# A change to a kernel

A Trainium2 kernel in raw Bass. Each change is traced through the code before it is run; then its result is given, and at the end why.

## The inputs

From the reference program:

~~~python
kernel_name = 'mk_dlrm_tower_d1_rec_r8_87a5d5'
~~~

The reference program's inputs, by name, type and shape:

~~~text
dense_ctx: float32 [2048, 16]
ids: int32 [2048, 32]
tbl_0: float32 [1250, 64]
tbl_1: float32 [1250, 64]
tbl_2: float32 [1250, 64]
tbl_3: float32 [12500, 64]
tbl_4: float32 [125000, 64]
tbl_5: float32 [1250, 64]
tbl_6: float32 [125000, 64]
tbl_7: float32 [1000, 64]
tbl_8: float32 [1000, 64]
tbl_9: float32 [1000, 64]
tbl_10: float32 [125000, 64]
tbl_11: float32 [1000, 64]
tbl_12: float32 [1000, 64]
tbl_13: float32 [1250, 64]
tbl_14: float32 [1250, 64]
tbl_15: float32 [1000, 64]
tbl_16: float32 [1250, 64]
tbl_17: float32 [1000, 64]
tbl_18: float32 [1000, 64]
tbl_19: float32 [12500, 64]
tbl_20: float32 [1000, 64]
tbl_21: float32 [1250, 64]
tbl_22: float32 [1000, 64]
tbl_23: float32 [1250, 64]
tbl_24: float32 [1000, 64]
tbl_25: float32 [1000, 64]
tbl_26: float32 [12500, 64]
tbl_27: float32 [1000, 64]
tbl_28: float32 [1000, 64]
tbl_29: float32 [1250, 64]
tbl_30: float32 [1250, 64]
tbl_31: float32 [1250, 64]
W_top1: float32 [512, 512]
b_top1: float32 [512]
W_top2: float32 [512, 256]
b_top2: float32 [256]
W_top3: float32 [256, 1]
~~~

## The kernel

This version passes the check below.

~~~python
from contextlib import ExitStack
from itertools import chain, islice
import concourse.bass as bass
from concourse import mybir
F32 = mybir.dt.float32
F32R = mybir.dt.float32r
F16 = mybir.dt.float16
I32 = mybir.dt.int32
ALU = mybir.AluOpType
ACT = mybir.ActivationFunctionType
BATCH, FIELDS, DIM, CTX = 2048, 32, 64, 16
P = 128
UNIT = 2 * P
UNITS = BATCH // UNIT
SELECTED = [7, 8, 9, 11, 12, 15, 17, 18, 20, 22, 24, 25]
GATHERED = [f for f in range(FIELDS) if f not in SELECTED]
N_SEL, N_GAT = len(SELECTED), len(GATHERED)
KROWS = 125
PARTS = 2
RING = 4
SEL_BANK = 2
STAGES = N_SEL // SEL_BANK
GAT_BANK = 4
Q = 4
CH = FIELDS // Q
ROUNDS = 2
PER_ROUND = 32 // ROUNDS
H1, H2 = 512, 256
J1, J2 = H1 // P, H2 // P
def grouped(fields, size):
    return [fields[i:i + size] for i in range(0, len(fields), size)]
def runs(fields):
    out, i = [], 0
    while i < len(fields):
        k = i + 1
        step = fields[k] - fields[i] if k < len(fields) else 1
        while k < len(fields) and fields[k] - fields[k - 1] == step:
            k += 1
        out.append((i, fields[i], step, k - i))
        i = k
    return out
SEL_GROUPS, GAT_GROUPS = grouped(SELECTED, SEL_BANK), grouped(GATHERED, GAT_BANK)
NS = len(SEL_GROUPS)
NG = len(GAT_GROUPS) + 1
GROUPS = NS + NG
AHEAD = RING // SEL_BANK
assert GROUPS % 2 == 0 or UNITS % 2 == 0
def pair_row(n, m):
    return n * (2 * FIELDS - 1 - n) // 2 + m - n - 1
W1_LOADS = 1 + sum(((n + 1) % CH > 0) + (-(-(n + 1) // CH) < Q) for n in range(FIELDS - 1))
def bank_of(b, g):
    return (b * GROUPS + g) % 2
def dlrm_tower_kernel(nc, dense_ctx, ids, tables, w1, b1, w2, b2, w3, out):
    chunks = [tables[f].shape[0] // KROWS for f in SELECTED]
    first_chunk = [sum(chunks[:i]) for i in range(N_SEL)]
    most = max(chunks)
    stage_chunks = [(first_chunk[SEL_BANK * g], sum(chunks[SEL_BANK * g:SEL_BANK * (g + 1)])) for g in range(STAGES)]
    with ExitStack() as ctx:
        def sb(name, shape, dt):
            return ctx.enter_context(nc.sbuf_tensor(name, shape, dt))
        def psum(name, shape, dt):
            return ctx.enter_context(nc.psum_tensor(name, shape, dt))
        def sem(name):
            return ctx.enter_context(nc.semaphore(name))
        ident = sb("ident", [P, P], F32)
        row_ids = {c: sb(f"row_ids{c}", [P, c], F32) for c in sorted(set(chunks))}
        ids_sel = sb("ids_sel", [P, BATCH // P, N_SEL], F32)
        ids_t = sb("ids_t", [N_SEL, BATCH], F16)
        ids_unit = [sb(f"ids_unit{b}", [P, 2, FIELDS], I32) for b in range(2)]
        ctx_unit = [sb(f"ctx_unit{b}", [P, 2, 32], F32) for b in range(2)]
        ids_wide = [sb(f"ids_wide{b}", [P, N_SEL, UNIT], F16) for b in range(2)]
        tabs = sb("tabs", [KROWS, sum(chunks), PARTS, DIM], F32R)
        onehot = [sb(f"onehot{r}", [KROWS, most, UNIT], F32R) for r in range(RING)]
        rows0 = sb("rows0", [P, N_GAT, 2, DIM], F32)
        rows1_prods = sb("rows1_prods", [P, N_GAT * 2 * DIM + CH * UNIT], F32)
        rows = [rows0[:], rows1_prods[:, 0:N_GAT * 2 * DIM].rearrange("p (k h d) -> p k h d", k=N_GAT, h=2)]
        prods = rows1_prods[:, N_GAT * 2 * DIM:].rearrange("p (c s) -> p c s", c=CH)
        moved = [sb(f"moved{b}", [P, SEL_BANK, P], F32) for b in range(2)]
        vecs = sb("vecs", [P, P, FIELDS], F32)
        prods_hi = sb("prods_hi", [P, CH, UNIT], F32R)
        prods_lo = sb("prods_lo", [P, CH, UNIT], F32R)
        w1_hi = sb("w1_hi", [P, CH, H1], F32R)
        w1_lo = sb("w1_lo", [P, CH, H1], F32R)
        w2_sb = sb("w2_sb", [P, J1, H2], F32)
        w3_sb = sb("w3_sb", [P, J2], F32)
        b1_sb = sb("b1_sb", [P, J1], F32)
        b2_sb = sb("b2_sb", [P, J2], F32)
        h1 = sb("h1", [P, J1, UNIT], F32)
        h2_ids = sb("h2_ids", [P, 4 * UNIT], F32)
        h2 = h2_ids[:, 0:J2 * UNIT].rearrange("p (j s) -> p j s", j=J2)
        ids_all = h2_ids[:, J2 * UNIT:].bitcast(I32).rearrange("p (t f) -> p t f", f=FIELDS)
        y = [sb(f"y{b}", [1, UNIT], F32) for b in range(2)]
        w1_stage = rows1_prods[:, 0:CH * H1].rearrange("p (c j) -> p c j", c=CH)
        stage = [h1[0:KROWS].rearrange("p j s -> p (j s)").rearrange("p (k d) -> p k d", d=DIM),
                 h2_ids[0:KROWS].rearrange("p (k d) -> p k d", d=DIM)]
        assert max(k for _, k in stage_chunks) * DIM <= J1 * UNIT
        vecs_ps = psum("vecs_ps", [P, 2, 512], F32)
        prods_ps = psum("prods_ps", [P, ROUNDS, 2, PER_ROUND, FIELDS], F32)
        h1_ps = psum("h1_ps", [P, J1, UNIT], F32)
        h2_ps = prods_ps[:, 0, 0, :, :].rearrange("p i m -> p (i m)").rearrange("p (j s) -> p j s", j=J2)
        y_ps = prods_ps[0:1, 0, 1, 0:UNIT // FIELDS, :].rearrange("p i m -> p (i m)")
        idt_ps = prods_ps[0:N_SEL].rearrange("p r h i m -> p (r h i m)")
        def sel_bank(bank):
            return vecs_ps[:, bank, :].rearrange("p (k h s) -> p k h s", k=SEL_BANK, h=2)
        def gat_bank(bank):
            return vecs_ps[:, bank, :].rearrange("p (k s) -> p k s", k=GAT_BANK)
        def of_round(t, r):
            return t.rearrange("p c (x i) -> p c x i", i=32)[:, :, :, PER_ROUND * r:PER_ROUND * (r + 1)]
        ids_scratch = nc.dram_tensor("ids_scratch", (N_SEL, BATCH), F16, kind="Internal").ap()
        ids_all_in = sem("ids_all_in")
        ids_in = [sem(f"ids_in{b}") for b in range(2)]
        ctx_in = [sem(f"ctx_in{b}") for b in range(2)]
        wide_in = [sem(f"wide_in{b}") for b in range(2)]
        stage_in = [sem(f"stage_in{b}") for b in range(2)]
        scratch_out = sem("scratch_out")
        w1_in = sem("w1_in")
        w_in = sem("w_in")
        rows_in = [sem(f"rows_in{b}") for b in range(2)]
        y_out = [sem(f"y_out{b}") for b in range(2)]
        ident_zero = sem("ident_zero")
        ident_ready = sem("ident_ready")
        row_ids_ready = sem("row_ids_ready")
        w1_zero = sem("w1_zero")
        ctx_zero = sem("ctx_zero")
        ids_float = sem("ids_float")
        ids_turned = sem("ids_turned")
        ids_t_ready = sem("ids_t_ready")
        tabs_hi_ready = sem("tabs_hi_ready")
        tabs_ready = sem("tabs_ready")
        w1_hi_ready = sem("w1_hi_ready")
        w1_ready = sem("w1_ready")
        onehot_ready = sem("onehot_ready")
        first_used = sem("first_used")
        group_full = sem("group_full")
        moved_ready = sem("moved_ready")
        sel_emptied = sem("sel_emptied")
        gat_emptied = sem("gat_emptied")
        gram_full = sem("gram_full")
        prods_step = sem("prods_step")
        hi_ready = sem("hi_ready")
        lo_ready = sem("lo_ready")
        h1_full = sem("h1_full")
        h1_ready = sem("h1_ready")
        h2_full = sem("h2_full")
        h2_ready = sem("h2_ready")
        y_full = sem("y_full")
        y_free = sem("y_free")
        y_ready = sem("y_ready")
        passed = {e: sem(f"passed_{e}") for e in ("pe", "pool", "sp")}
        block = ctx.enter_context(nc.Block())
        @block.sync
        def _(sp):
            def load_unit(n, b):
                sp.dma_start(ids_unit[b][:], ids[bass.ds(n * UNIT, UNIT), :].rearrange("(h p) f -> p h f", p=P))\
                  .then_inc(ids_in[b], 16)
                sp.dma_start(ctx_unit[b][:, :, 0:CTX],
                             dense_ctx[bass.ds(n * UNIT, UNIT), :].rearrange("(h p) f -> p h f", p=P))\
                  .then_inc(ctx_in[b], 16)
            def load_wide(n, b):
                sp.dma_start(ids_wide[b][:], ids_scratch[:, bass.ds(n * UNIT, UNIT)].partition_broadcast(P))\
                  .then_inc(wide_in[b], 16)
            def load_w1(n):
                q = (n + 1) // CH
                m = n + 1
                if m % CH:
                    sp.dma_start(w1_stage[32 * q + n:32 * q + n + 1, m - CH * q:CH, :],
                                 w1[pair_row(n, m):pair_row(n, m) + CH * (q + 1) - m, :]
                                 .rearrange("(a k) j -> a k j", a=1)).then_inc(w1_in, 16)
                    q += 1
                if q < Q:
                    m = CH * q
                    sp.dma_start(w1_stage[32 * q + n:P:32, :, :],
                                 w1[pair_row(n, m):pair_row(n, m) + CH * (Q - q), :]
                                 .rearrange("(q k) j -> q k j", k=CH)).then_inc(w1_in, 16)
            sp.sem_inc(y_free, 2)
            sp.dma_start(ids_all, ids.rearrange("(t p) f -> p t f", p=P)).then_inc(ids_all_in, 16)
            sp.wait_ge(ctx_zero, 2)
            load_unit(0, 0)
            sp.wait_ge(w1_zero, 1)
            sp.dma_start(w1_stage[0:CTX, 0, :], w1[FIELDS * (FIELDS - 1) // 2:, :]).then_inc(w1_in, 16)
            for n in range(FIELDS - 1):
                load_w1(n)
            sp.wait_ge(scratch_out, 16)
            load_wide(1, 1)
            load_unit(1, 1)
            sp.dma_start(b1_sb[:], b1.rearrange("(c p) -> p c", p=P), allow_slow_non_contiguous=True)\
              .then_inc(w_in, 16)
            sp.dma_start(b2_sb[:], b2.rearrange("(c p) -> p c", p=P), allow_slow_non_contiguous=True)\
              .then_inc(w_in, 16)
            sp.dma_start(w3_sb[:], w3.rearrange("(c p) a -> p (c a)", p=P), allow_slow_non_contiguous=True)\
              .then_inc(w_in, 16)
            sp.dma_start(w2_sb[:], w2.rearrange("(c p) j -> p c j", p=P)).then_inc(w_in, 16)
            def load_next(n, i, b):
                sp.wait_ge(rows_in[b], 16 * 2 * N_GAT * (i + 1))
                sp.sem_inc(passed["sp"], 1)
                sp.wait_ge(group_full, GROUPS * (n + 2))
                sp.sem_inc(passed["sp"], 1)
                load_unit(n + 2, b)
                sp.wait_ge(onehot_ready, N_SEL * (n + 1))
                sp.sem_inc(passed["sp"], 1)
                load_wide(n + 2, b)
            def store(n, i, b):
                sp.wait_ge(y_ready, n + 2)
                sp.sem_inc(passed["sp"], 1)
                sp.dma_start(out[bass.ds(n * UNIT, UNIT), :].rearrange("s a -> a s"), y[b][:]).then_inc(y_out[b], 16)
                sp.wait_ge(y_out[b], 16 * (i + 1))
                sp.sem_inc(y_free, 1)
            load_next(0, 0, 0)
            with sp.Fori(0, UNITS // 2 - 2) as i:
                load_next(2 * i + 1, i, 1)
                store(2 * i, i, 0)
                load_next(2 * i + 2, i + 1, 0)
                store(2 * i + 1, i, 1)
            load_next(UNITS - 3, UNITS // 2 - 2, 1)
            for n in range(UNITS - 4, UNITS):
                store(n, n // 2, n % 2)
        @block.gpsimd
        def _(pool):
            nc.gpsimd.memset(w1_stage, 0.0).then_inc(w1_zero, 1)
            nc.gpsimd.memset(ident[:], 0.0).then_inc(ident_zero, 1)
            pool.wait_ge(ident_zero, 1)
            nc.gpsimd.affine_select(out=ident[:], in_=ident[:], compare_op=ALU.not_equal, fill=1.0, base=0,
                                    pattern=[[-1, P]], channel_multiplier=1).then_inc(ident_ready, 1)
            for c, t in row_ids.items():
                nc.gpsimd.iota(t[:], pattern=[[1, c]], base=0, channel_multiplier=c,
                               allow_small_or_imprecise_dtypes=True).then_inc(row_ids_ready, 1)
            def gather(i, b):
                pool.wait_ge(ids_in[b], 16 * (i + 1))
                pool.wait_ge(gat_emptied, NG * (2 * i + b + 1))
                pool.sem_inc(passed["pool"], 1)
                for k, f in enumerate(GATHERED):
                    for h in range(2):
                        nc.gpsimd.indirect_dma_start(
                            out=rows[b][:, k, h, :], out_offset=None, in_=tables[f],
                            in_offset=bass.IndirectOffsetOnAxis(ap=ids_unit[b][:, h, f:f + 1], axis=0))\
                          .then_inc(rows_in[b], 16)
            gather(0, 0)
            pool.wait_ge(w1_ready, 1)
            gather(0, 1)
            with pool.Fori(1, UNITS // 2) as i:
                for b in range(2):
                    gather(i, b)
        @block.scalar
        def _(act):
            act.sem_inc(gat_emptied, 2 * NG)
            act.sem_inc(y_ready, 1)
            def gathered(n, b):
                for g, fields in enumerate(GAT_GROUPS):
                    act.wait_ge(group_full, GROUPS * (n + 1) + NS + g + 1)
                    bank = gat_bank(bank_of(b, NS + g))
                    for at, f, step_, count in runs(fields):
                        last = nc.scalar.copy(
                            vecs[:, :, f:f + step_ * (count - 1) + 1:step_].rearrange("p s f -> p f s"),
                            bank[:, at:at + count, :])
                    last.then_inc(gat_emptied, 1)
            def move(n, g, b):
                act.wait_ge(group_full, GROUPS * (n + 1) + g + 1)
                bank = bank_of(b, g)
                nc.scalar.copy(moved[bank][0:DIM], sel_bank(bank)[DIM:P, :, 0, :])
                nc.scalar.copy(moved[bank][DIM:P], sel_bank(bank)[0:DIM, :, 1, :]).then_inc(moved_ready, 1)
            def products(n, r, s):
                if s == 0:
                    act.wait_ge(gram_full, ROUNDS * n + r + 1)
                for q in range(Q):
                    c0 = 1 if q == 0 else 0
                    nc.scalar.copy(
                        of_round(prods[32 * q:32 * q + 32, c0:CH, :], r)
                        .rearrange("p c (h s) i -> p h s i c", h=2)[:, :, s],
                        prods_ps[32 * s:32 * s + 32, r, :, :, CH * q + c0:CH * q + CH])\
                      .then_inc(prods_step, 1)
            def high(n):
                act.wait_ge(prods_step, ROUNDS * Q * Q * (n + 1))
                nc.scalar.copy(prods_hi[:], prods).then_inc(hi_ready, 1)
            def layer1(n, half):
                act.wait_ge(h1_full, 2 * n + half + 1)
                for j in range(2 * half, 2 * half + 2):
                    nc.scalar.activation(h1[:, j, :], h1_ps[:, j, :], ACT.Relu, bias=b1_sb[:, j:j + 1])\
                      .then_inc(h1_ready, 1)
            def layers23(n, b):
                act.wait_ge(h2_full, n + 1)
                for j in range(J2):
                    nc.scalar.activation(h2[:, j, :], h2_ps[:, j, :], ACT.Relu, bias=b2_sb[:, j:j + 1])\
                      .then_inc(h2_ready, 1)
                act.wait_ge(y_full, n + 1)
                act.wait_ge(y_free, n + 1)
                nc.scalar.copy(y[b][:], y_ps).then_inc(y_ready, 1)
            def vectors(n, b):
                gathered(n, b)
                act.wait_ge(group_full, GROUPS * (n + 2))
                act.wait_ge(lo_ready, n + 1)
                bank = bank_of(b, GROUPS - 1)
                nc.scalar.copy(prods[0:32, 0, :], vecs_ps[0:32, bank, 0:UNIT]).then_inc(gat_emptied, 1)
            def step(n, b, before):
                vectors(n, b)
                for g in range(2):
                    move(n + 1, g, 1 - b)
                for r in range(ROUNDS):
                    for s in range(Q):
                        products(n, r, s)
                if before:
                    layer1(n - 1, 0)
                for g in range(2, NS - 2):
                    move(n + 1, g, 1 - b)
                if before:
                    layer1(n - 1, 1)
                high(n)
                for g in range(NS - 2, NS):
                    move(n + 1, g, 1 - b)
                if before:
                    layers23(n - 1, 1 - b)
            def load_stage(g):
                for k in range(SEL_BANK * g, SEL_BANK * (g + 1)):
                    at = first_chunk[k] - stage_chunks[g][0]
                    act.dma_start(stage[g % 2][:, at:at + chunks[k], :],
                                  tables[SELECTED[k]].rearrange("(p c) d -> p c d", c=chunks[k]))\
                       .then_inc(stage_in[g % 2], 16)
            def high_tables(g):
                act.wait_ge(stage_in[g % 2], 16 * SEL_BANK * (g // 2 + 1))
                c0, k = stage_chunks[g]
                nc.scalar.copy(tabs[:, c0:c0 + k, 0, :], stage[g % 2][:, 0:k, :]).then_inc(tabs_hi_ready, 1)
            load_stage(0)
            act.wait_ge(ids_float, 1)
            load_stage(1)
            act.wait_ge(ids_turned, 1)
            nc.scalar.copy(ids_t[:, BATCH // 2:], idt_ps[:, BATCH // 2:]).then_inc(ids_t_ready, 1)
            act.wait_ge(ids_t_ready, 2)
            act.dma_start(ids_scratch, ids_t[:]).then_inc(scratch_out, 16)
            for g in range(STAGES):
                high_tables(g)
                if g == 0:
                    act.wait_ge(scratch_out, 16)
                    act.dma_start(ids_wide[0][:], ids_scratch[:, 0:UNIT].partition_broadcast(P))\
                       .then_inc(wide_in[0], 16)
                if g >= 1 and g + 1 < STAGES:
                    act.wait_ge(tabs_ready, g)
                    load_stage(g + 1)
                if g >= STAGES // 2:
                    move(0, g - STAGES // 2, 0)
            act.wait_ge(w1_in, 16 * W1_LOADS)
            nc.scalar.copy(w1_hi[:], w1_stage).then_inc(w1_hi_ready, 1)
            act.wait_ge(w_in, 16 * 4)
            for g in range(STAGES - STAGES // 2, NS):
                move(0, g, 0)
            step(0, 0, False)
            with act.Fori(0, UNITS // 2 - 1) as i:
                step(2 * i + 1, 1, True)
                step(2 * i + 2, 0, True)
            for half in range(2):
                layer1(UNITS - 2, half)
            layers23(UNITS - 2, 0)
            vectors(UNITS - 1, 1)
            for r in range(ROUNDS):
                for s in range(Q):
                    products(UNITS - 1, r, s)
            high(UNITS - 1)
            for half in range(2):
                layer1(UNITS - 1, half)
            layers23(UNITS - 1, 1)
        @block.vector
        def _(dve):
            dve.sem_inc(lo_ready, 1)
            for b in range(2):
                nc.vector.memset(ctx_unit[b][:], 0.0).then_inc(ctx_zero, 1)
            dve.wait_ge(ids_all_in, 16)
            for at, f, step_, count in runs(SELECTED):
                last = nc.vector.tensor_copy(ids_sel[:, :, at:at + count],
                                             ids_all[:, :, f:f + step_ * (count - 1) + 1:step_])
            last.then_inc(ids_float, 1)
            def low_tables(g):
                c0, k = stage_chunks[g]
                dve.wait_ge(tabs_hi_ready, g + 1)
                nc.vector.tensor_tensor(tabs[:, c0:c0 + k, 1, :], stage[g % 2][:, 0:k, :],
                                        tabs[:, c0:c0 + k, 0, :].bitcast(F32), ALU.subtract).then_inc(tabs_ready, 1)
            def one_hot(n, k, b):
                before = k - RING if k >= RING else N_SEL - 1 - (N_SEL - 1 - k) % RING
                units, g = (n + 1 if k >= RING else n), before // SEL_BANK
                if before % SEL_BANK == 0:
                    dve.wait_ge(first_used, NS * units + g + 1)
                else:
                    dve.wait_ge(group_full, GROUPS * units + g + 1)
                for c in range(chunks[k]):
                    last = nc.vector.tensor_scalar(onehot[k % RING][:, c, :], ids_wide[b][0:KROWS, k, :],
                                                   row_ids[chunks[k]][0:KROWS, c:c + 1], None, ALU.is_equal)
                last.then_inc(onehot_ready, 1)
            def one_hots(n, ks, b):
                for k in ks:
                    one_hot(n, k, b)
            def add(n, g, b):
                dve.wait_ge(moved_ready, NS * n + g + 1)
                bank = bank_of(b, g)
                (_, f, step_, count), = runs(SEL_GROUPS[g])
                for h in range(2):
                    half = slice(DIM * h, DIM * h + DIM)
                    last = nc.vector.tensor_tensor(
                        vecs[half, :, f:f + step_ * (count - 1) + 1:step_].rearrange("p s f -> p f s"),
                        sel_bank(bank)[half, :, h, :], moved[bank][half], ALU.add)
                last.then_inc(sel_emptied, 1)
            def low(n):
                dve.wait_ge(hi_ready, n + 1)
                nc.vector.tensor_tensor(prods_lo[:], prods, prods_hi[:].bitcast(F32), ALU.subtract)\
                  .then_inc(lo_ready, 1)
            def pair(n, g, b):
                one_hots(n, range(SEL_BANK * g, SEL_BANK * (g + 1)), b)
            def step(n, i1, b):
                dve.wait_ge(wide_in[1 - b], 16 * (i1 + 1))
                for g in range(AHEAD):
                    pair(n + 1, g, 1 - b)
                for g in range(2):
                    pair(n + 1, g + AHEAD, 1 - b)
                dve.wait_ge(gram_full, ROUNDS * (n + 1))
                for g in range(2):
                    add(n + 1, g, 1 - b)
                for g in range(2, NS - AHEAD):
                    pair(n + 1, g + AHEAD, 1 - b)
                    add(n + 1, g, 1 - b)
                low(n)
                for g in range(NS - AHEAD, NS):
                    add(n + 1, g, 1 - b)
            dve.wait_ge(ids_turned, 1)
            nc.vector.tensor_copy(ids_t[:, 0:BATCH // 2], idt_ps[:, 0:BATCH // 2]).then_inc(ids_t_ready, 1)
            for g in range(2):
                low_tables(g)
            dve.wait_ge(row_ids_ready, len(row_ids))
            dve.wait_ge(wide_in[0], 16)
            for g in range(NS):
                pair(0, g, 0)
                if g + 2 < STAGES:
                    low_tables(g + 2)
                if g >= AHEAD:
                    add(0, g - AHEAD, 0)
                if g == NS - 2:
                    dve.wait_ge(w1_hi_ready, 1)
                    nc.vector.tensor_tensor(w1_lo[:], w1_stage, w1_hi[:].bitcast(F32), ALU.subtract)\
                      .then_inc(w1_ready, 1)
            for g in range(NS - AHEAD, NS):
                add(0, g, 0)
            step(0, 0, 0)
            with dve.Fori(0, UNITS // 2 - 1) as i:
                step(2 * i + 1, i + 1, 1)
                step(2 * i + 2, i + 1, 0)
            low(UNITS - 1)
        @block.tensor
        def _(pe):
            pe.sem_inc(first_used, NS)
            pe.sem_inc(group_full, GROUPS)
            def take(products, count=None):
                for _ in islice(products, count):
                    pass
            def select(n, groups, b):
                take(select_steps(n, groups, b))
            def select_steps(n, groups, b):
                for g in groups:
                    if g < 2:
                        pe.wait_ge(gat_emptied, NG * (n + 2) - 1 + g)
                    else:
                        pe.wait_ge(sel_emptied, NS * n + g - 1)
                    for at in range(SEL_BANK):
                        k = SEL_BANK * g + at
                        pe.wait_ge(onehot_ready, N_SEL * n + k + 1)
                        for c in range(chunks[k]):
                            last = nc.tensor.matmul(
                                vecs_ps[:, bank_of(b, g), UNIT * at:UNIT * (at + 1)],
                                tabs[:, first_chunk[k] + c, :, :].rearrange("p a d -> p (a d)"),
                                onehot[k % RING][:, c, :], start=(c == 0), stop=(c == chunks[k] - 1),
                                skip_group_check=True)
                            if c == chunks[k] - 1:
                                last.then_inc(first_used if at < SEL_BANK - 1 else group_full, 1)
                            yield
            def turn(n, i, b, between=(), each=0):
                pe.wait_ge(rows_in[b], 16 * 2 * N_GAT * (i + 1))
                for x in range(NG):
                    if x < 2:
                        pe.wait_ge(sel_emptied, NS * (n + 1) - 1 + x)
                    else:
                        pe.wait_ge(gat_emptied, NG * (n + 2) + x - 1)
                    bank = bank_of(b, NS + x)
                    if x == NG - 1:
                        pe.wait_ge(ctx_in[b], 16 * (i + 1))
                        for h in range(2):
                            last = nc.tensor.transpose(gat_bank(bank)[0:32, h, :], ctx_unit[b][:, h, :], ident[:])
                    else:
                        for at in range(len(GAT_GROUPS[x])):
                            last = nc.tensor.transpose(
                                gat_bank(bank)[:, at, :],
                                rows[b][:, GAT_BANK * x + at, :, :].rearrange("p h d -> p (h d)"), ident[:])
                    last.then_inc(group_full, 1)
                    take(between, each)
            def gram(n, r, outs=0, between=(), each=0):
                if r == 0:
                    pe.wait_ge(gat_emptied, NG * (n + 3))
                    pe.wait_ge(sel_emptied, NS * (n + 1))
                    if not isinstance(n, int) or n > 0:
                        pe.wait_ge(y_ready, outs)
                    pe.sem_inc(passed["pe"], 1)
                for i in range(PER_ROUND):
                    for h in range(2):
                        for s in range(Q):
                            v = vecs[DIM * h:DIM * h + DIM, 32 * s + PER_ROUND * r + i, :]
                            last = nc.tensor.matmul(prods_ps[32 * s:32 * s + 32, r, h, i, :], v, v, start=True, stop=True,
                                                    skip_group_check=True)
                    if i == PER_ROUND - 1:
                        last.then_inc(gram_full, 1)
                    take(between, each)
            def layer1(n, half):
                take(layer1_steps(n, half))
            def layer1_steps(n, half):
                if half == 0:
                    pe.wait_ge(lo_ready, n + 2)
                for j in range(2 * half, 2 * half + 2):
                    block_j = slice(P * j, P * j + P)
                    for c in range(CH):
                        terms = ((w1_hi, prods_hi), (w1_hi, prods_lo), (w1_lo, prods_hi))
                        for t, (w, z) in enumerate(terms):
                            last = nc.tensor.matmul(h1_ps[:, j, :], w[:, c, block_j], z[:, c, :],
                                                    start=(c == 0 and t == 0),
                                                    stop=(c == CH - 1 and t == len(terms) - 1))
                            if j == 2 * half + 1 and c == CH - 1 and t == len(terms) - 1:
                                last.then_inc(h1_full, 1)
                            yield
            def layers23(n, grams):
                pe.wait_ge(prods_step, Q * Q * (ROUNDS * grams - 1))
                for j in range(J1):
                    pe.wait_ge(h1_ready, J1 * n + j + 1)
                    for o in range(J2):
                        last = nc.tensor.matmul(h2_ps[:, o, :], w2_sb[:, j, P * o:P * o + P], h1[:, j, :],
                                                start=(j == 0 and o == 0), stop=(j == J1 - 1), skip_group_check=True)
                last.then_inc(h2_full, 1)
                for o in range(J2):
                    pe.wait_ge(h2_ready, J2 * n + o + 1)
                    last = nc.tensor.matmul(y_ps, w3_sb[:, o:o + 1], h2[:, o, :], start=(o == 0), stop=(o == J2 - 1))
                last.then_inc(y_full, 1)
            pe.wait_ge(ident_ready, 1)
            pe.wait_ge(ids_float, 1)
            for t in range(BATCH // P):
                last = nc.tensor.transpose(idt_ps[:, P * t:P * t + P], ids_sel[:, t, :], ident[:])
            last.then_inc(ids_turned, 1)
            for g in range(NS):
                pe.wait_ge(tabs_ready, g + 1)
                select(0, [g], 0)
            pe.wait_ge(ids_t_ready, 2)
            pe.wait_ge(w1_ready, 1)
            pe.wait_ge(w_in, 16 * 4)
            def step(n, i, b, before):
                layer = chain(*(layer1_steps(n - 1, half) for half in range(2))) if before else iter(())
                turn(n, i, b, layer, 4)
                first = select_steps(n + 1, range(2), 1 - b)
                gram(n, 0, n, first, 2)
                take(first)
                gram(n, 1, n, layer, 3)
                select(n + 1, range(2, NS - 2), 1 - b)
                take(layer)
                select(n + 1, range(NS - 2, NS), 1 - b)
                if before:
                    layers23(n - 1, n + 1)
            step(0, 0, 0, False)
            with pe.Fori(0, UNITS // 2 - 1) as i:
                step(2 * i + 1, i, 1, True)
                step(2 * i + 2, i + 1, 0, True)
            for half in range(2):
                layer1(UNITS - 2, half)
            layers23(UNITS - 2, UNITS - 1)
            turn(UNITS - 1, UNITS // 2 - 1, 1)
            for r in range(ROUNDS):
                gram(UNITS - 1, r, UNITS)
            for half in range(2):
                layer1(UNITS - 1, half)
            layers23(UNITS - 1, UNITS)
_INS = ["dense_ctx", "ids"] + [f"tbl_{f}" for f in range(FIELDS)] + ["W_top1", "b_top1", "W_top2", "b_top2", "W_top3"]
def kernel(**inputs):
    import numpy as _np
    import concourse.bacc as _bacc
    from concourse import mybir as _mybir
    from concourse.bass_utils import run_bass_kernel_spmd as _run
    nc = _bacc.Bacc("TRN2", target_bir_lowering=False, num_devices=1)
    arrays, args = {}, {}
    for name in _INS:
        a = _np.ascontiguousarray(inputs[name])
        arrays[f"in_{name}_dram"] = a
        args[name] = nc.dram_tensor(f"in_{name}_dram", a.shape, _mybir.dt.from_np(a.dtype), kind="ExternalInput").ap()
    out = nc.dram_tensor("out_0_dram", (BATCH, 1), _mybir.dt.float32, kind="ExternalOutput").ap()
    dlrm_tower_kernel(nc, args["dense_ctx"], args["ids"], [args[f"tbl_{f}"] for f in range(FIELDS)], args["W_top1"],
                      args["b_top1"], args["W_top2"], args["b_top2"], args["W_top3"], out)
    r = _run(nc, [arrays], core_ids=[0])
    return r.results[0]["out_0_dram"]
~~~

## The check

Each version is built for the chip and then run in the instruction-level simulator with its race detector on. The run must end, and the outputs must be finite and agree with the reference within bounds. A version can fail by a data race, a semaphore race, a deadlock, NaN or inf, wrong values, a read of memory that it has not written, or a refusal by the build. The simulator fills memory that was never written with NaN and refuses most reads of bytes that still belong to an earlier tile.

## Change 1, to the kernel above

~~~diff
--- before.py
+++ after.py
@@ -106,6 +106,11 @@
             return vecs_ps[:, bank, :].rearrange("p (k s) -> p k s", k=GAT_BANK)
         def of_round(t, r):
             return t.rearrange("p c (x i) -> p c x i", i=32)[:, :, :, PER_ROUND * r:PER_ROUND * (r + 1)]
+        def evacuate(copy, r, s, q):
+            c0 = 1 if q == 0 else 0
+            return copy(of_round(prods[32 * q:32 * q + 32, c0:CH, :], r)
+                        .rearrange("p c (h s) i -> p h s i c", h=2)[:, :, s],
+                        prods_ps[32 * s:32 * s + 32, r, :, :, CH * q + c0:CH * q + CH])
         ids_scratch = nc.dram_tensor("ids_scratch", (N_SEL, BATCH), F16, kind="Internal").ap()
         ids_all_in = sem("ids_all_in")
         ids_in = [sem(f"ids_in{b}") for b in range(2)]
@@ -137,6 +142,7 @@
         gat_emptied = sem("gat_emptied")
         gram_full = sem("gram_full")
         prods_step = sem("prods_step")
+        dve_step = sem("dve_step")
         hi_ready = sem("hi_ready")
         lo_ready = sem("lo_ready")
         h1_full = sem("h1_full")
@@ -262,12 +268,7 @@
                 if s == 0:
                     act.wait_ge(gram_full, ROUNDS * n + r + 1)
                 for q in range(Q):
-                    c0 = 1 if q == 0 else 0
-                    nc.scalar.copy(
-                        of_round(prods[32 * q:32 * q + 32, c0:CH, :], r)
-                        .rearrange("p c (h s) i -> p h s i c", h=2)[:, :, s],
-                        prods_ps[32 * s:32 * s + 32, r, :, :, CH * q + c0:CH * q + CH])\
-                      .then_inc(prods_step, 1)
+                    evacuate(nc.scalar.copy, r, s, q).then_inc(prods_step, 1)
             def high(n):
                 act.wait_ge(prods_step, ROUNDS * Q * Q * (n + 1))
                 nc.scalar.copy(prods_hi[:], prods).then_inc(hi_ready, 1)
@@ -345,14 +346,19 @@
             with act.Fori(0, UNITS // 2 - 1) as i:
                 step(2 * i + 1, 1, True)
                 step(2 * i + 2, 0, True)
-            for half in range(2):
-                layer1(UNITS - 2, half)
+            vectors(UNITS - 1, 1)
+            for s in range(Q):
+                products(UNITS - 1, 0, s)
+            layer1(UNITS - 2, 0)
+            act.wait_ge(prods_step, Q * Q * (ROUNDS * UNITS - 1))
+            nc.scalar.copy(of_round(prods_hi, 0), of_round(prods, 0)).then_inc(hi_ready, 1)
+            layer1(UNITS - 2, 1)
+            for s in range(Q // 2):
+                products(UNITS - 1, 1, s)
+            act.wait_ge(prods_step, Q * Q * (ROUNDS * UNITS - 1) + Q * Q // 2)
+            act.wait_ge(dve_step, Q * Q // 2)
+            nc.scalar.copy(of_round(prods_hi, 1), of_round(prods, 1)).then_inc(hi_ready, 1)
             layers23(UNITS - 2, 0)
-            vectors(UNITS - 1, 1)
-            for r in range(ROUNDS):
-                for s in range(Q):
-                    products(UNITS - 1, r, s)
-            high(UNITS - 1)
             for half in range(2):
                 layer1(UNITS - 1, half)
             layers23(UNITS - 1, 1)
@@ -438,7 +444,16 @@
             with dve.Fori(0, UNITS // 2 - 1) as i:
                 step(2 * i + 1, i + 1, 1)
                 step(2 * i + 2, i + 1, 0)
-            low(UNITS - 1)
+            dve.wait_ge(hi_ready, UNITS)
+            nc.vector.tensor_tensor(of_round(prods_lo, 0), of_round(prods, 0), of_round(prods_hi, 0).bitcast(F32),
+                                    ALU.subtract).then_inc(lo_ready, 1)
+            dve.wait_ge(gram_full, ROUNDS * UNITS)
+            for s in range(Q // 2, Q):
+                for q in range(Q):
+                    evacuate(nc.vector.tensor_copy, 1, s, q).then_inc(dve_step, 1)
+            dve.wait_ge(hi_ready, UNITS + 1)
+            nc.vector.tensor_tensor(of_round(prods_lo, 1), of_round(prods, 1), of_round(prods_hi, 1).bitcast(F32),
+                                    ALU.subtract).then_inc(lo_ready, 1)
         @block.tensor
         def _(pe):
             pe.sem_inc(first_used, NS)
@@ -446,8 +461,6 @@
             def take(products, count=None):
                 for _ in islice(products, count):
                     pass
-            def select(n, groups, b):
-                take(select_steps(n, groups, b))
             def select_steps(n, groups, b):
                 for g in groups:
                     if g < 2:
@@ -466,7 +479,7 @@
                             if c == chunks[k] - 1:
                                 last.then_inc(first_used if at < SEL_BANK - 1 else group_full, 1)
                             yield
-            def turn(n, i, b, between=(), each=0):
+            def turn(n, i, b, between, each):
                 pe.wait_ge(rows_in[b], 16 * 2 * N_GAT * (i + 1))
                 for x in range(NG):
                     if x < 2:
@@ -485,12 +498,12 @@
                                 rows[b][:, GAT_BANK * x + at, :, :].rearrange("p h d -> p (h d)"), ident[:])
                     last.then_inc(group_full, 1)
                     take(between, each)
-            def gram(n, r, outs=0, between=(), each=0):
+            def gram(n, r, between, each):
                 if r == 0:
                     pe.wait_ge(gat_emptied, NG * (n + 3))
                     pe.wait_ge(sel_emptied, NS * (n + 1))
                     if not isinstance(n, int) or n > 0:
-                        pe.wait_ge(y_ready, outs)
+                        pe.wait_ge(y_ready, n)
                     pe.sem_inc(passed["pe"], 1)
                 for i in range(PER_ROUND):
                     for h in range(2):
@@ -501,11 +514,9 @@
                     if i == PER_ROUND - 1:
                         last.then_inc(gram_full, 1)
                     take(between, each)
-            def layer1(n, half):
-                take(layer1_steps(n, half))
-            def layer1_steps(n, half):
+            def layer1_steps(n, half, lows=1):
                 if half == 0:
-                    pe.wait_ge(lo_ready, n + 2)
+                    pe.wait_ge(lo_ready, n + 1 + lows)
                 for j in range(2 * half, 2 * half + 2):
                     block_j = slice(P * j, P * j + P)
                     for c in range(CH):
@@ -536,34 +547,34 @@
             last.then_inc(ids_turned, 1)
             for g in range(NS):
                 pe.wait_ge(tabs_ready, g + 1)
-                select(0, [g], 0)
+                take(select_steps(0, [g], 0))
             pe.wait_ge(ids_t_ready, 2)
             pe.wait_ge(w1_ready, 1)
             pe.wait_ge(w_in, 16 * 4)
             def step(n, i, b, before):
-                layer = chain(*(layer1_steps(n - 1, half) for half in range(2))) if before else iter(())
-                turn(n, i, b, layer, 4)
+                layer = layer1_steps(n - 1, 0) if before else iter(())
                 first = select_steps(n + 1, range(2), 1 - b)
-                gram(n, 0, n, first, 2)
-                take(first)
-                gram(n, 1, n, layer, 3)
-                select(n + 1, range(2, NS - 2), 1 - b)
+                turn(n, i, b, layer, 3)
+                gram(n, 0, first, 2)
+                gram(n, 1, layer, 2)
                 take(layer)
-                select(n + 1, range(NS - 2, NS), 1 - b)
+                take(select_steps(n + 1, range(2, NS - 2), 1 - b))
+                if before:
+                    take(layer1_steps(n - 1, 1))
+                take(select_steps(n + 1, range(NS - 2, NS), 1 - b))
                 if before:
                     layers23(n - 1, n + 1)
             step(0, 0, 0, False)
             with pe.Fori(0, UNITS // 2 - 1) as i:
                 step(2 * i + 1, i, 1, True)
                 step(2 * i + 2, i + 1, 0, True)
+            layer = chain(layer1_steps(UNITS - 2, 0), layer1_steps(UNITS - 2, 1))
+            turn(UNITS - 1, UNITS // 2 - 1, 1, layer, 4)
+            gram(UNITS - 1, 0, layer, 3)
+            gram(UNITS - 1, 1, layer, 2)
+            layers23(UNITS - 2, UNITS)
             for half in range(2):
-                layer1(UNITS - 2, half)
-            layers23(UNITS - 2, UNITS - 1)
-            turn(UNITS - 1, UNITS // 2 - 1, 1)
-            for r in range(ROUNDS):
-                gram(UNITS - 1, r, UNITS)
-            for half in range(2):
-                layer1(UNITS - 1, half)
+                take(layer1_steps(UNITS - 1, half, 2))
             layers23(UNITS - 1, UNITS)
 _INS = ["dense_ctx", "ids"] + [f"tbl_{f}" for f in range(FIELDS)] + ["W_top1", "b_top1", "W_top2", "b_top2", "W_top3"]
 def kernel(**inputs):
~~~

### Trace

1. Hunks in order.
- Helper `evacuate(copy, r, s, q)`: same slices of `prods` and `prods_ps` as the old copy.
- New semaphore `dve_step`.
- ACT `products` calls the helper.
- ACT tail: `vectors(7)` and round 0 of `products(7)` move ahead of `layer1(6, 0)`. `prods_hi` is written in two round halves, and `layers23(6)` comes after both.
- DVE tail: `prods_lo` in two halves. DVE also evacuates s = 2, 3 of round 1.
- PE: `select` and `layer1` dropped; `turn` and `gram` signatures change; the `y_ready` target becomes `n`; `layer1_steps` gets `lows`.
- PE `step`: layer-1 half 0 is spread over `turn` and `gram(n, 1)`, `take(first)` is gone, and half 1 follows groups 2 and 3.
- PE tail: both halves of layer 1 of unit 6 are interleaved with the turn and grams of unit 7.

Constants: UNITS = 8, NS = 6, NG = 6, GROUPS = 12, Q = 4, CH = 8, ROUNDS = 2, PER_ROUND = 16.

2. `evacuate`. `c0` and both slices match the old lines. For q = 0, c runs from 1 to 7 on both sides; for the other q, 8 columns on both sides. ACT increments one per q, so 32 per unit through unit 6. `of_round(prods_hi, 0)` calls `.rearrange` on a tensor rather than on a sliced AP. The documented form `tensor.rearrange(...)` makes this plausible, though no printed passing line does it on a bare SBUF tensor. A small build risk remains.

3. Does removing `take(first)` drop select matmuls? `gram(n, 0, first, 2)` takes 16 × 2 = 32 steps. `first` covers groups 0 and 1. The assert `max(k for _, k in stage_chunks) * DIM <= J1 * UNIT` gives k × 64 <= 1024, so k <= 16 per group and at most 32 steps. The increment comes before the `yield`, so the 32nd take includes it. Nothing is dropped.

4. Is half 0 of layer 1 finished in `step`? Half 0 has 2 × 8 × 3 = 48 steps. `turn` takes 6 × 3 = 18 and `gram(n, 1)` takes 16 × 2 = 32, so 50 are offered and `take(layer)` finds none. Half 1 then runs after groups 2 and 3.

5. Does the new place of half 1 deadlock? For n = 1, groups 2 and 3 of unit 2 wait for `sel_emptied` 13 and 14, that is `add(2, 0)` and `add(2, 1)`. These need ACT moves 0 and 1, which stand before `products`, and `gram_full` 4, which PE has already issued. ACT then meets `layer1(0, 0)`, which half 0 satisfies, moves groups 2 and 3, and waits in `layer1(0, 1)` for half 1. PE reaches half 1 without needing anything later from ACT. Groups 4 and 5 need the adds of groups 2 and 3, whose moves precede that ACT wait. No cycle. The first, middle and last trips (n = 1, 3, 6) have the same relative counts.

6. In the loop, is `prods_hi` protected? ACT runs `layer1(n - 1, 1)`, waiting `h1_full` >= 2(n - 1) + 2, before `high(n)`. So every layer-1 matmul of n - 1 has finished before the overwrite. DVE's `low(n)` follows `hi_ready`. The loop is ordered.

7. Tail counts. `lo_ready` is 1 + 7 = 8 after unit 6, matching PE's first wait for layer 1 of unit 6. The two final subtracts bring 9 and 10, and `lows=2` waits for 7 + 1 + 2 = 10. `hi_ready` is 7, then 8 and 9, matching UNITS and UNITS + 1. `prods_step` is 7 × 32 + 16 = 240 after round 0 and 248 after ACT's half of round 1; `dve_step` reaches 8. All targets can be met.

8. PSUM in the tail. `gram(7, 0)` waits for `y_ready` >= 7; the initial 1 plus `layers23` of units 0 to 5 gives 7. So ACT has read `y_ps` of unit 5 before its bank is rewritten. PE's `layers23(6, 8)` waits for 16 × 15 = 240, so round 0 is evacuated before `h2_ps` is written there. In round 1, ACT reads partitions 0 to 63 and DVE 64 to 127 of the same banks. The Trainium skill's PSUM page says different quadrants of one bank may be accessed at the same time. DVE takes one PSUM input and writes SBUF, which is legal.

9. Is the first half-write of `prods_hi` in the tail ordered after layer 1 of unit 6? ACT's order is:
`layer1(UNITS - 2, 0)`
`act.wait_ge(prods_step, Q * Q * (ROUNDS * UNITS - 1))`
`nc.scalar.copy(of_round(prods_hi, 0), of_round(prods, 0)).then_inc(hi_ready, 1)`
`layer1(UNITS - 2, 1)`.
The wait in `layer1(6, 0)` is `h1_full` >= 13, raised at step 48 of the chained 96. The wait for 14, raised at step 96, comes only after the copy.

10. Which PE steps can other waits cover? PE takes 6 × 4 = 24 in `turn`. In `gram(7, 0)` it takes 3 after each i. The `gram_full` increment to 15 stands before the last take, so 24 + 15 × 3 = 69 steps precede it. ACT's `products(7, 0)` waits for exactly 15. The `prods_step` target 240 counts ACT's own copies and says nothing more about PE. So steps 70 to 96 are not covered.

11. What do those steps read? Half 1 is steps 49 to 96, with j = 3 at 73 to 96. Each passes `z[:, c, :]` with z being `prods_hi` or `prods_lo`, all 256 columns of chunk c. They are issued in `gram(7, 1)` at 2 per i, through i = 11. The copy writes columns 0 to 15 of every 32 in all eight chunks of `prods_hi`. These are the same bytes, written with unit 7 while unit 6 is still being multiplied, and no semaphore stands between them.

12. Could another wait cover it indirectly? `vectors(7)` waits for `group_full` 108, raised inside `turn`, and for `lo_ready` 8; both precede step 70. `hi_ready` is not awaited by PE before layer 1 of unit 7. The engines run independently, as the Trainium skill's overview states, so slow ACT copies are not an ordering. The suspicion stands.

13. The same fault reaches `prods_lo`. DVE waits only for `hi_ready` >= 8, which the early copy raises, then writes `of_round(prods_lo, 0)`, while steps 70 to 96 include terms with `prods_lo`. The round 1 copies come after `layer1(6, 1)` and are ordered.

14. Weighing. Loop, counts, banks and dropped takes all close. The first fault expected is the unordered ACT write of `prods_hi` against PE's reads of it in half 1 of unit 6, with `prods_lo` following. The missing edge exists on every schedule, so the race detector should report it. Wrong values would depend on timing, and the bare-tensor `.rearrange` is only a minor build risk. The forecast is a data race.

Verdict before the run: it fails with a data race (chance of passing: 4 in 100).

### Result

The version failed with a data race.

~~~text
RaceCondition: Single-core race (core 0)
WRITE(prods_hi) without proper synchronization with prior op READ(prods_hi) which is PE instruction #3607, but this WRITE is only synchronized with PE instructions through #3585.
Prior Instruction I-3880 :  PE Matmult out=[dt.float32@h1_ps_set+768:[[1024, 128], [1, 256]]] in=[dt.float32r@prods_hi_set:[[2048, 128], [1, 256]], dt.float32r@w1_lo_set+384:[[4096, 128], [1, 128]]] start_tensor_calc=False stop_tensor_calc=False tile_size=(128, 128) tile_position=(0, 0) 
Current Instruction I-1193 : ACT TensorCopy wait:S[prods_step]>=240 out=[dt.float32r@prods_hi_set:[[2048, 128], [32, 64], [1, 16]]] in=[dt.float32@rows1_prods_set+2560:[[4608, 128], [32, 64], [1, 16]]]  update:S[hi_ready]++1
~~~

## Trying a fix

Steps 9 to 11 found it: PE #3607 reads `prods_hi` with `w1_lo_set+384` (j = 3), while ACT I-1193, waiting `prods_step` >= 240, is ordered only through PE #3585. A repair must put the wait for `h1_full` 14 before that copy; this also closes step 13's `prods_lo` race.

~~~diff
--- before.py
+++ after.py
@@ -351,7 +351,7 @@
                 products(UNITS - 1, 0, s)
             layer1(UNITS - 2, 0)
+            layer1(UNITS - 2, 1)
             act.wait_ge(prods_step, Q * Q * (ROUNDS * UNITS - 1))
             nc.scalar.copy(of_round(prods_hi, 0), of_round(prods, 0)).then_inc(hi_ready, 1)
-            layer1(UNITS - 2, 1)
             for s in range(Q // 2):
                 products(UNITS - 1, 1, s)
~~~

`h1_full` 14 follows every layer-1 matmul of unit 6, so both the ACT copy and, through `hi_ready` 8, the DVE subtract come after their reads. PE reaches that increment in `gram(7, 1)` without a wait on either half-copy, so no cycle arises, and no count changes. The remaining risk is a hidden fault in the tail, where ACT and DVE touch interleaved columns of `prods` and different quadrants of one PSUM bank. A pass is likely. Chance of passing: 87 in 100.

The patched version passed the check.

The run confirms that no reported race or deadlock is left in the patched version; it was not run on a chip. The patch cures the fault and keeps the interleaved matmuls, the split copies and the DVE evacuation. It gives up the overlap of the round 0 copy with half 1 of layer 1 and puts two activations before that copy. A bare `act.wait_ge(h1_full, 2 * UNITS - 2)` there would leave the activations behind it. The "must" of the try is too strict: had PE taken 5 steps after each i of `gram(7, 0)`, all 96 steps would stand before the `gram_full` increment to 15, for which ACT already waits.

## Why change 1 failed

A write must be ordered after the last read, by another engine, of the bytes that it overwrites. The message and the code both show that ACT's copy was not. Before the change, ACT ran both `layer1` halves of unit 6 before `high(UNITS - 1)`, so that wait was always there.

A chip lacks the edge too: the Trainium skill's overview calls unsynchronised access by two engines a real hazard. Whether values actually change depends on timing.

The trace in hindsight. The forecast of the trace was right. Steps 9 and 10 decided it. Step 11 is false in "They are issued in `gram(7, 1)`", if said of all of half 1: steps 49 to 72 leave earlier, 70 to 72 in the last take of `gram(7, 0)`, and only 73 to 96 in `gram(7, 1)`. The result settles step 2's doubt: `.rearrange` on the bare tensor built. Step 13's `prods_lo` race was not reported, since the run stopped at `prods_hi`.

To carry over. When a tail overlaps one unit's matmuls with the next unit's evacuation, count which matmul each semaphore value covers, and require that each write be ordered after the last read of the bytes that it overwrites.
